# A change to a kernel

A Trainium2 kernel in raw Bass. Each change is traced through the code before it is run; then its result is given, and at the end why.

## The inputs

The reference program's inputs, by name, type and shape:

~~~text
x: float32 [3125, 128]
src: int32 [103125]
dst: int32 [103125]
edge_attr_16: float32 [103125, 16]
edge_weight: float32 [103125]
L0_gnn_W: float32 [128, 128]
L0_gnn_a_src: float32 [128]
L0_gnn_a_dst: float32 [128]
L0_gnn_ln_gamma: float32 [128]
L0_gnn_ln_beta: float32 [128]
L1_gnn_req_emb: float32 [1, 16]
L1_gnn_W1f: float32 [160, 128]
L1_gnn_b1f: float32 [128]
L1_gnn_W2f: float32 [128, 128]
L1_gnn_b2f: float32 [128]
L1_gnn_W1b: float32 [160, 128]
L1_gnn_b1b: float32 [128]
L1_gnn_W2b: float32 [128, 128]
L1_gnn_b2b: float32 [128]
L1_gnn_Wu: float32 [128, 128]
L1_gnn_bu: float32 [128]
L1_gnn_eps: float32 [1]
~~~

## The kernel

This version passes the check below. Parts that the changes do not touch are left out, as marked.

~~~python
from contextlib import ExitStack
import concourse.bass as bass
from concourse import mybir
ALU = mybir.AluOpType
ACT = mybir.ActivationFunctionType
AX = mybir.AxisListType
F32 = mybir.dt.float32
BF16 = mybir.dt.bfloat16
I32 = mybir.dt.int32
I16 = mybir.dt.int16
P = 128
D = 128
N = 3125
R = 125
NB = N // R
NC = NB + 1
E = 103125
EH = (E // 2, E - E // 2)
B = 12
BC = 8
TURN = 24
HT = 17
NT = 2 * HT * TURN
Q = NT // B
HALF = NT // 2
EA = 16
REQ = 16
TN = N + 1
GT = 4
WIN = 64
NPASS = -(-N // WIN)
AW = N + WIN
AWS = N + 144
EPS = 1e-5
SLOPE = 0.2
MAGIC = 12582912.0
FAR = 2.0 ** 110
NEVER = -1.5e38
CH = 5
HB = 3
HW = D + 2
NPA = 6
NQ = 4
TQ = NT // NQ
GD = 6
UE = GD * P
NU = NT // GD
UQ = NU // NQ
STEPS = NU // 2
SQ = STEPS // NQ
WD = 40
K3 = 3 * WD
NPD = -(-N // WD)
NH = N + 25 * P
NR = 4
NHP = 3
R15 = 120
RW = D + 4
ONE, ED, WGT, SLO = D, D + 1, D + 2, D + 3
G0 = 2
SG = 8
ST = SG * G0
TU = 16
NG = SG * TU
SLACK = NG * G0 - TQ
SPARE = (NG * G0 + SLACK) // G0
RR = (SPARE + NC) * G0 * P
LAG = 3
NS = NQ * TU
ROWS = 5
GW = D + 2
QS = 2
QU = QS * UQ
DST, QC = RW, RW + 1
RWA = RW + 1 + D
TS = QS * NG * G0
WS = 144
CT = 4
CS = TS // CT
QB = 4
GB = 3
RANKED = ((0, 3), (3, 7), (7, 10), (10, 13))
FILLED = ((0, 7), (7, 14), (14, 20), (20, 26))
CD = HALF // CT
EB = 3
ROWB = -(-QS * RR * RWA // RW)
# ... lines 87 to 91 left out
WORDS_H = (ROWB + (NQ - QS) * RR) * RW
WORDS_D = WORDS_H + 3 * NH * HW // 2
WORDS_B = WORDS_D + NT * P // 2
WORDS = WORDS_B + 4 * NU
SW = -(-WORDS // (3 * P))
C_ID, C_TRI, C_IOTA = 0, P, 2 * P
C_P = C_IOTA + NG
C_PB = C_P + 1
C_INC = C_PB + 1
C_S3 = C_INC + NB + 1
C_W = C_S3 + TURN
def turn_at(n):
    k = n - SQ - LAG
    if k < 0 or k // SQ >= NQ or k % SQ >= TU:
        return None
    return k // SQ * TU + k % SQ
def step_of(t):
    return SQ + LAG + t // TU * SQ + t % TU
def place(t, c, late):
    return 8 * (step_of(t) + late) + 4 * late + c
def chunk_at(i):
    t = turn_at(i // 8 - (i % 8 >= 4))
    return None if t is None else (t, i % 4, i % 8 >= 4)
LAST = next(n for n in range(1000, 0, -1) if turn_at(n) is not None) + 3
def scattered(q, r):
    return len([u for u in range(UQ * q) if u % NR == r])
def dst_chunk(j):
    d = CD * (j + 1) // CS - 1
    return d if 0 <= j < CS and d >= CD * j // CS else None
def counted_at(n):
    first = sum(7 if k <= 6 else 6 for k in range(1, n))
    many = 0 if n < 1 or n >= SQ else 7 if n <= 6 else 6
    return [(g, g - first < 4) for g in range(first, min(first + many, NT // BC))]
def prepared_at(n):
    q, k = divmod(n - 1, 1 + len(RANKED))
    return (q + 1, k) if n >= 1 and q + 1 < NQ else (None, None)
def build(nc, a, out, scr):
    with ExitStack() as ctx:
        def sb(name, shape, dt):
            return ctx.enter_context(nc.sbuf_tensor(name, shape, dt))
        def sem(name):
            return ctx.enter_context(nc.semaphore(name))
        bank = [ctx.enter_context(nc.psum_tensor(f"bank{i}", [P, 512], F32)) for i in range(8)]
# ... lines 135 to 141 left out
        cst = sb("cst", [P, C_W], F32)
        identb = sb("identb", [P, P], BF16)
        trib = sb("trib", [P, P], BF16)
        nfar = sb("nfar", [P, P], BF16)
        strip = sb("strip", [P, 2 * NC], BF16)
# ... lines 147 to 179 left out
        AR = 27616
# ... lines 181 to 187 left out
        def taker(start=0):
            at[0] = start
            def take(n):
                n += n % 2
                v = arena[:, at[0]:at[0] + n]
                at[0] += n
                assert at[0] <= AR, at[0]
                return v
            return take
# ... lines 197 to 212 left out
        lr_ = take(ST)
        lp = take(3 * ST // 2).bitcast(BF16).rearrange("p (j k) -> p j k", j=3)
        gs = take(ST)
        xs = [take(ST) for _ in range(2)]
# ... lines 217 to 294 left out
        names = (
# ... lines 296 to 299 left out
            "ohl uc rc ev "
            "sb sbc ab oht es e0 lp lt lr xm mxd gd dmd gm grd xsd exd fxd mt mtp mq mbd prb pv zs zdone "
            "wl1 xa xm1 none hn root1 norm1 gam bet exps var2 dev2 root2 norm2 tp1 tc1 pp pca pcd cm u3d onesr "
            "ea addh msg ohd pso nextw q1 q2 hf out0 outd outs fld spturn").split()
# ... lines 304 to 317 left out
        def ring(t, c, late):
            return bank[2 + place(t, c, late) % 3][0:R, :]
        def tables(k, g):
            return 16 * ((k == 0) + sum(min(2, NB - 2 * q_) for q_ in range(g) if q_ % 3 == k))
        def table_out(eng, copy, q_):
            name, nb = "pca" if q_ < NPA else "pcd", min(2 * q_ + 2, NB) - 2 * q_
            both = bank[2 + q_ % 2][0:R, 0:2 * D * nb].rearrange("p (b h d) -> p b h d", h=2, d=D)
            eng.wait_ge(s["pp"], q_ + 1)
            copy(ptab[:, 2 * q_:2 * q_ + nb, 0:D], both[:, :, 0, :]).then_inc(s[name], 1)
            if q_ >= 3:
                eng.wait_ge(s_pst[q_ % 3], tables(q_ % 3, q_))
            copy(pout[q_ % 3][0:R, 0:D * nb].rearrange("p (b d) -> p b d", d=D), both[:, :, 1, :]).then_inc(s[name], 1)
        def table_is_out(eng, q_):
            if q_ < NPA:
                eng.wait_ge(s["pca"], 2 * (q_ + 1))
            else:
                eng.wait_ge(s["pcd"], 2 * (q_ + 1 - NPA))
        def loads_before(r):
            return len(range(r, NS, ROWS))
        def src_read(t):
            return t + 1 + min(t + 1, QS * TU)
# ... lines 339 to 378 left out
            def fill(q, blocks):
                h, w = (0, RWA) if q < QS else (1, RW)
                sp.wait_ge(s["fl"], q + 1)
                for k in blocks:
                    v = sp.value_load(fillr[0:1, q, k:k + 1], min_val=0, max_val=2 * RR - G0 * P)
                    sp.dma_start(rec[h][bass.ds(v, G0 * P), :].rearrange("(t p) w -> p t w", p=P),
                                 fillrow[:, 0:w].rearrange("p (o w) -> p o w", o=1).to_broadcast([P, G0, w])
                                 ).then_inc(s_fill[q], 16)
            def fill_rest(q, piece):
                m = SLACK // len(FILLED)
                h, w = (0, RWA) if q < QS else (1, RW)
                v = sp.value_load(fillr[0:1, q, 32 + NB:32 + NB + 1], min_val=0, max_val=2 * RR - SLACK * P)
                sp.dma_start(rec[h][bass.ds(v + m * P * piece, m * P), :].rearrange("(t p) w -> p t w", p=P),
                             fillrow[:, 0:w].rearrange("p (o w) -> p o w", o=1).to_broadcast([P, m, w])
                             ).then_inc(s["zps"], 16)
# ... lines 394 to 396 left out
            def window(u):
                b = sp.value_load(ubase[0:1, u:u + 1], min_val=0, max_val=N - 1)
                with sp.Fori(0, passes) as kp:
                    sp.wait_ge(s_use[u % NR], passes * (u // NR) + kp + 1)
                    sp.dma_start(hwin[u % NR], hrow[bass.ds(b * 3 + kp * K3, K3), :]).then_inc(s_hw[u % NR], 16)
            def dst_rows(d):
                if d >= 2:
                    sp.wait_ge(s["ohl"], 2 * (d - 1))
                sp.dma_start(dring[d % 2], drow[2 * d:2 * d + 2, :].rearrange("(o u) e -> o (u e)", o=1)
                             .to_broadcast([K3, 2 * UE])).then_inc(s_dr[d % 2], 16)
# ... lines 407 to 420 left out
            def edge_columns(n):
                if n >= 2:
                    sp.wait_ge(s["ea"], 2 * (n - 1))
                sp.dma_start(eat[n % 2][1:EA + 1, :], a["eaT"][1:EA + 1, 2 * UE * n:2 * UE * (n + 1)]
                             ).then_inc(s_ld[n % 2], 16)
# ... lines 426 to 453 left out
            def row(name):
                return a[name].rearrange("(o p) -> o p", o=1)
            def col(name):
                return a[name].rearrange("(p o) -> p o", o=1)
# ... lines 458 to 477 left out
            def edge_rows(kp, i):
                if i >= QB:
                    sp.wait_ge(s["mxd"], kp * CS + (4 * NS + 2 * (i - QB) + 2))
                q, k = i // (NG * G0 // 8), i % (NG * G0 // 8)
                sp.dma_start(qrow[i % QB], rec[0][RR * q + 8 * P * k:RR * q + 8 * P * (k + 1), QC:QC + D].rearrange(
                    "(k p) w -> p k w", p=P)).then_inc(s_rows[i % QB], 16)
            def edge_columns_of(kp, e):
                if e >= 2:
                    sp.wait_ge(s["ea"], kp * CD + (QU + EB * (e - 1)))
                sp.dma_start(eat[e % 2][1:EA + 1, :], a["eaT"][1:EA + 1, HALF * P + 2 * UE * e:HALF * P + 2 * UE * (e + 1)]
                             ).then_inc(s_ld[e % 2], 16)
# ... lines 489 to 513 left out
            def link(ins):
                n_piece[0] += 1
                ins.then_inc(s["hn"], 1)
                pool.wait_ge(s["hn"], n_piece[0])
# ... lines 518 to 550 left out
            def rest(k):
                bl = slice(CH * k, CH * (k + 1))
                y = yb[:, CH * D * k:CH * D * (k + 1)].rearrange("p (b d) -> p b d", d=D)
                no = den[0:R, CH * k:CH * (k + 1)].rearrange("p (b o) -> p b o", o=1).to_broadcast([R, CH, D])
                pool.tensor_tensor(y, hs[0:R, bl, 0:D], no, ALU.mult).then_inc(s["hn"], 1)
                pool.wait_ge(s["hn"], n_piece[0] + 2 * k + 1)
                pool.tensor_tensor(y, y, h0[:, bl, :], ALU.add).then_inc(s["hn"], 1)
            def plus_beta(k):
                y = ya[:, CH * D * k:CH * D * (k + 1)].rearrange("p (b d) -> p b d", d=D)
                be = gbc[0:R, D:2 * D].rearrange("p (o d) -> p o d", o=1).to_broadcast([R, CH, D])
                pool.wait_ge(s["gam"], k + 1)
                pool.tensor_tensor(y, y, be, ALU.add).then_inc(s["bet"], 1)
# ... lines 563 to 584 left out
        def _(act):
            n_step = [0]
            def link(ins):
                n_step[0] += 1
                ins.then_inc(s["asteps"], 1)
                act.wait_ge(s["asteps"], n_step[0])
            act.wait_ge(s["cst"], 16)
            act.copy(identb[:, :], ident).then_inc(s["asteps"], 1)
            act.copy(trib[:, :], tri).then_inc(s["asteps"], 1)
            act.activation(nfar[:, :], ident, ACT.Copy, scale=-FAR).then_inc(s["asteps"], 1)
            act.activation(hilo[0:32, :], ident[0:32, 0:NC], ACT.Copy, scale=float(P)).then_inc(s["asteps"], 1)
# ... lines 596 to 608 left out
            def h_out(g):
                b0, b1 = HB * g, min(HB * g + HB, NB)
                act.wait_ge(s["hp"], g + 1)
                act.copy(hs[0:R, b0:b1, :].rearrange("p b w -> p (b w)"),
                         bank[6 + g % 2][0:R, 0:HW * (b1 - b0)]).then_inc(s["hcp"], 1)
                if g >= NHP:
                    act.wait_ge(s_hst[g % NHP], 32 * (g // NHP))
                act.copy(hp3[g % NHP][0:R, 0:b1 - b0, 0, :],
                         bank[6 + g % 2][0:R, 0:HW * (b1 - b0)].rearrange("p (b w) -> p b w", w=HW)).then_inc(s["hpc"], 1)
            def h_stored(g):
                b0, b1 = HB * g, min(HB * g + HB, NB)
                act.wait_ge(s["h3"], g + 1)
                rows_of = hrow[3 * R * b0:3 * R * b1, :].rearrange("(b r j) c -> r b (j c)", r=R, j=3)
                for r0, r1 in ((0, R15), (R15, R)):
                    act.dma_start(rows_of[r0:r1], hp3[g % NHP][r0:r1, 0:b1 - b0, :, :].rearrange("p b j c -> p b (j c)")
                                  ).then_inc(s_hst[g % NHP], 16)
# ... lines 625 to 650 left out
            def edges_out(u):
                act.wait_ge(s["ea"], u + 1)
                for b in range(2):
                    act.copy(recr[u % NR][:, 3 * b:3 * b + 3, QC:QC + D],
                             bank[b][:, 0:3 * D].rearrange("p (k w) -> p k w", w=D)).then_inc(s["msg"], 1)
            def count_group(g, n_a):
                act.wait_ge(s["rels"], 2)
                if n_a:
                    act.wait_ge(s["oha"], n_a)
                for k in range(BC):
                    act.activation(sqr[:, k, :], iota[:, 0:R], ACT.Square, scale=-1.0,
                                   bias=crd[:, BC * g + k:BC * g + k + 1]).then_inc(s["sqm"], 1)
                act.wait_ge(s["sqm"], BC * (n_a + 1))
                if g >= 4:
                    act.wait_ge(s["cntd"], g - 3)
                act.activation(ohr[g % 4], sqr, ACT.Relu, scale=-1.0, bias=onesf[:, 0:1]).then_inc(s["oha"], 1)
            n_a = [0]
            def src_column(t):
                act.wait_ge(s_rows[t % ROWS], 16 * (t // ROWS + 1))
                if t < QS * TU:
                    act.copy(dsts[:, ST * t:ST * (t + 1)], rows[t % ROWS][:, :, DST]).then_inc(s["sb"], 1)
                    act.copy(slos[:, ST * t:ST * (t + 1)], rows[t % ROWS][:, :, SLO]).then_inc(s["sb"], 1)
                else:
                    if t >= QS * TU + 2:
                        act.wait_ge(s["sbc"], 4 * (t - 1))
                    act.copy(sbf[t % 2], rows[t % ROWS][:, :, SLO]).then_inc(s["sb"], 1)
# ... lines 677 to 696 left out
            def logit_row(t):
                act.wait_ge(s["lt"], t + 1)
                if t:
                    act.wait_ge(s["xm"], 4 * t)
                act.copy(lrow[0:3 * ST, :], bank[6][0:3 * ST, P:2 * P]).then_inc(s["lr"], 1)
            def factors(t):
                act.wait_ge(s["dmd"], t + 1)
                if t >= 2:
                    act.wait_ge(s["zs"], SG * (t - 1))
                act.activation(fc[t % 2], dm[t % 2], ACT.Exp).then_inc(s["fxd"], 1)
            def weights(t):
                act.wait_ge(s["xsd"], t + 1)
                if t >= 2:
                    act.wait_ge(s["prb"], SG * (t - 1))
                act.activation(ex[t % 2], xs[t % 2], ACT.Exp).then_inc(s["exd"], 1)
# ... lines 712 to 744 left out
            def less_one(k):
                v = xagain[:, CH * D * k:CH * D * (k + 1)]
                act.activation(v, v, ACT.Copy, bias=-1.0).then_inc(s["xm1"], 1)
            def norm1(k):
                for b in range(CH * k, CH * (k + 1)):
                    act.activation(ya[:, D * b:D * (b + 1)], ya[:, D * b:D * (b + 1)], ACT.Identity,
                                   scale=rs1[0:R, b:b + 1], bias=nm1[0:R, b:b + 1]).then_inc(s["norm1"], 1)
            def exps(k):
                act.wait_ge(s["bet"], k + 1)
                w = slice(CH * D * k, CH * D * (k + 1))
                act.activation(yb[:, w], ya[:, w], ACT.Exp).then_inc(s["exps"], 1)
            def norm2(k):
                act.wait_ge(s["root2"], 1 if k < 3 else 2)
                for b in range(CH * k, CH * (k + 1)):
                    act.activation(yc[:, D * b:D * (b + 1)], h0[:, b, :], ACT.Relu, scale=rs2[0:R, b:b + 1],
                                   bias=nm2[0:R, b:b + 1]).then_inc(s["norm2"], 1)
            ngh = (NB + 3) // 4
            def transposed(g):
                w = R * (min(4 * g + 4, NB) - 4 * g)
                act.wait_ge(s["tp1"], g + 1)
                act.copy(h1T[:, R * 4 * g:R * 4 * g + w], bank[g % 2][:, 0:w]).then_inc(s["tc1"], 1)
            def table(g):
                for q_ in range(2 * g, min(2 * g + 2, NPA)):
                    table_out(act, act.copy, q_)
            for k in range(NB // CH):
                less_one(k)
            act.wait_ge(s["root1"], 1)
            act.activation(rs1[0:R, 0:NB], rs1[0:R, 0:NB], ACT.Sqrt).then_inc(s["root1"], 1)
            act.wait_ge(s["root1"], 3)
            for k in range(NB // CH):
                norm1(k)
                if k >= 2:
                    exps(k - 2)
            exps(NB // CH - 2)
            exps(NB // CH - 1)
            g = 0
            for k in range(NB // CH):
                if k in (0, 2):
                    b = slice(0, 3 * CH) if k == 0 else slice(3 * CH, NB)
                    act.wait_ge(s["var2"], 3 if k == 0 else NB // CH)
                    act.activation(rs2[0:R, b], rs2[0:R, b], ACT.Sqrt).then_inc(s["dev2"], 1)
                norm2(k)
                while g < ngh and min(4 * g + 4, NB) <= CH * (k + 1):
                    transposed(g)
                    if g:
                        table(g - 1)
                    g += 1
            table(ngh - 1)
            for g in range(ngh):
                w = D * (min(4 * g + 4, NB) - 4 * g)
                act.wait_ge(s["q1"], g + 1)
                act.copy(xagain[:, 4 * D * g:4 * D * g + w], bank[4 + g % 2][0:R, 0:w]).then_inc(s["q2"], 1)
            act.wait_ge(s["bases"], 2)
            passes = act.value_load(npass[0:1, 0:1], min_val=1, max_val=NPASS)
            with act.Fori(0, passes) as kp:
                for j in range(CS + 2):
                    if j < CS:
                        act.wait_ge(s["sbc"], kp * CS + (4 * NS + j + 1))
                        if j >= 2:
                            act.wait_ge(s["oht"], kp * CS + (4 * NS + j - 1))
                        act.activation(distc[j % 2], bank[2 + j % 2][0:R, :], ACT.Abs, bias=niota[0:R, :]
                                       ).then_inc(s["ab"], 1)
                        act.wait_ge(s["ab"], kp * CS + (4 * NS + j + 1))
                        if j >= 2:
                            act.wait_ge(s["xm"], kp * CS + (4 * NS + j - 1))
                        act.activation(ohtf[j % 2], distc[j % 2], ACT.Relu, scale=-1.0, bias=onesf[0:R, 0:1]
                                       ).then_inc(s["oht"], 1)
                    d = dst_chunk(j)
                    if d is not None:
                        act.wait_ge(s["addh"], kp * CD + (d + 1))
                        act.activation(pred[d % EB], pred[d % EB], ACT.Relu).then_inc(s["msg"], 1)
                    if 0 <= j - 1 < CS:
                        act.wait_ge(s["mxd"], kp * CS + (4 * NS + j))
                        act.activation(pres[(j - 1) % 2], pres[(j - 1) % 2], ACT.Relu).then_inc(s["exd"], 1)
                act.wait_ge(s["fld"], (kp + 1) * CD)
                act.wait_ge(s["zs"], (kp + 1) * TS + SG * NS)
                act.sem_inc(s["spturn"], 1)
        @block.tensor
        def _(pe):
            pe.wait_ge(s["cst"], 16)
            def column_counts(q):
                for k in range(NC):
                    pe.wait_ge(s["mask"], NC * q + k + 1)
                    mm = pe.matmul(bank[6][0:NC, 0:TQ], strip[:, NC - 1 - k:2 * NC - 1 - k], masks[:, k, :],
                                   start=(k == 0), stop=(k == NC - 1))
                mm.then_inc(s["colc"], 1)
                pe.wait_ge(s["tl"], q + 1)
                pe.matmul(bank[2][0:NC, 4:5], tri[0:NC, 0:NC], small[0:NC, 32:33], start=True, stop=True
                          ).then_inc(s["st"], 1)
                pe.wait_ge(s["fr"], q + 1)
                pe.matmul(bank[2][0:1, 32:32 + NC], small[0:NC, 36:37], ident[0:NC, 0:NC], start=True, stop=True)
                pe.matmul(bank[2][0:1, 64:64 + NC], small[0:NC, 37:38], ident[0:NC, 0:NC], start=True, stop=True
                          ).then_inc(s["frp"], 1)
            def ranks(q, pairs):
                pe.wait_ge(s["sk"], q + 1)
                for m in pairs:
                    n_ = NC // 2 * q + m
                    if n_ >= 3:
                        pe.wait_ge(s["mul"], n_ - 2)
                    for k in (2 * m, 2 * m + 1):
                        o = bank[3 + n_ % 3][:, TQ * (k % 2):TQ * (k % 2 + 1)]
                        pe.matmul(o, hilo[0:64, k:k + 1].to_broadcast([64, P]), sk, start=True, stop=False)
                        mm = pe.matmul(o, trib[:, :], masks[:, k, :], start=False, stop=True)
                    mm.then_inc(s["rk"], 1)
            def part_tables(q):
                pe.wait_ge(s["ge"], q + 1)
                pe.matmul(bank[5][0:R, 0:NG], onesf[0:NB, 0:R], ge[0:NB, :], start=True, stop=True)
                for j in range(3):
                    mm = pe.matmul(bank[5][0:R, NG * (j + 1):NG * (j + 2)], estp[0:NB, j, :], ob[0:NB, :],
                                   start=True, stop=True)
                if q:
                    mm = pe.matmul(bank[4][0:NG, 0:NG], lastb[0:NC, q - 1, :], ob[0:NC, :], start=True, stop=True)
                mm.then_inc(s["tb"], 1)
            pe.wait_ge(s["consts"], 1)
            column_counts(0)
            pe.wait_ge(s["wl"], 64)
            pe.matmul(bank[0][:, 0:2], wt[:, 0:D], wt[:, 2 * D:2 * D + 2], start=True, stop=True).then_inc(s["wa"], 1)
            pe.wait_ge(s["wl1"], 16 * 7)
            pe.wait_ge(s["zpd"], 2)
            pe.matmul(bank[1][0:1, 0:2 * D], wt[0:REQ, 2 * D + 2:2 * D + 3], wt[0:REQ, 3 * D:5 * D], start=True, stop=False)
            pe.matmul(bank[1][0:1, 0:2 * D], onesf[0:1, 0:1], wt[0:1, 5 * D:7 * D], start=False, stop=True
                      ).then_inc(s["wa"], 1)
            ranks(0, range(NC // 2))
            pe.wait_ge(s["wac"], 2)
            def h_rows(g):
                b0, b1 = HB * g, min(HB * g + HB, NB)
                pe.wait_ge(s["tcp"], g + 1)
                if g == 0:
                    pe.wait_ge(s["sk"], 1)
                if g >= 2:
                    pe.wait_ge(s["hpc"], g - 1)
                for b in range(b0, b1):
                    mm = pe.matmul(bank[6 + g % 2][0:R, HW * (b - b0):HW * (b - b0 + 1)],
                                   h0T[g % 2][:, R * (b - b0):R * (b - b0 + 1)], wt[:, D:2 * D + 2],
                                   start=True, stop=True)
                mm.then_inc(s["hp"], 1)
            for k in range(ng_h + 1):
                if k < ng_h:
                    b0, b1 = HB * k, min(HB * k + HB, NB)
                    pe.wait_ge(s["norm"], b1)
                    if k >= 2:
                        pe.wait_ge(s["tcp"], k - 1)
                    for b in range(b0, b1):
                        mm = pe.transpose(bank[k % 2][:, R * (b - b0):R * (b - b0 + 1)], h0[:, b, :], ident[0:R, 0:R])
                    mm.then_inc(s["tpd"], 1)
                if k >= 1:
                    h_rows(k - 1)
            pe.wait_ge(s["tcp"], ng_h)
            pe.wait_ge(s["hpc"], ng_h)
            pe.wait_ge(s["bases"], 1)
            passes = pe.value_load(npass[0:1, 1:2], min_val=1, max_val=NPD)
            def unit_rows(u):
                r = u % NR
                if 0 < u <= QU:
                    pe.wait_ge(s["msg"], 2 * u)
                elif u:
                    pe.wait_ge(s["ev"], 2 * u)
                for b in range(2):
                    pe.matmul(bank[b][:, 3 * HW:3 * HW + 1], zrow[0:1, 0:P], zrow[0:1, 0:1], start=True, stop=False)
                with pe.Fori(0, passes) as kp:
                    pe.wait_ge(s_hw[r], (passes * (u // NR) + kp + 1) * 16)
                    pe.wait_ge(s_oh[r], passes * (u // NR) + kp + 1)
                    for k in range(GD):
                        mm = pe.matmul(bank[k // 3][:, HW * (k % 3):HW * (k % 3 + 1)], ohd[r][:, P * k:P * (k + 1)],
                                       hwin[r], start=False, stop=False)
                    mm.then_inc(s_use[r], 1)
                for b in range(2):
                    mm = pe.matmul(bank[b][:, 3 * HW:3 * HW + 1], zrow[0:1, 0:P], zrow[0:1, 0:1], start=False, stop=True)
                mm.then_inc(s["uc"], 1)
            def unit_edges(u):
                n = u // 2
                pe.wait_ge(s_ld[n % 2], 16 * (n // 2 + 1))
                pe.wait_ge(s["ev"], 2 * u + 2)
                for k in range(GD):
                    mm = pe.matmul(bank[k // 3][:, D * (k % 3):D * (k % 3 + 1)],
                                   eat[n % 2][:, UE * (u % 2) + P * k:UE * (u % 2) + P * (k + 1)],
                                   wt[:, 5 * D:6 * D], start=True, stop=True)
                mm.then_inc(s["ea"], 1)
            counts = bank[7][0:R, 0:2 * NB]
            n_v = [0, 0]
            def count_group(g, mine):
                if mine:
                    n_v[0] += 1
                    pe.wait_ge(s["ohv"], n_v[0])
                else:
                    n_v[1] += 1
                    pe.wait_ge(s["oha"], n_v[1])
                pe.wait_ge(s["ohb"], g + 1)
                for k in range(BC):
                    mm = pe.matmul(counts, ohr[g % 4][:, k, :], ohb[g % 4][:, k, :], start=(g == 0 and k == 0),
                                   stop=(g == NT // BC - 1 and k == BC - 1))
                mm.then_inc(s["cntd"], 1)
            def ring_free(i):
                i -= 3
                while i >= 0 and chunk_at(i) is None:
                    i -= 3
                if i >= 0:
                    t, c, late = chunk_at(i)
                    if late:
                        pe.wait_ge(s["mxd"], 4 * t + c + 1)
                    else:
                        pe.wait_ge(s["ab"], 4 * t + c + 1)
            def spread(t, c):
                pe.wait_ge(s["sb"], src_read(t))
                ring_free(place(t, c, 0))
                o = ring(t, c, 0)
                sc = slos[:, ST * t:ST * (t + 1)] if t < QS * TU else sbf[t % 2]
                for k in range(4):
                    mm = pe.matmul(o[:, P * k:P * (k + 1)], sc[:, 4 * c + k:4 * c + k + 1].to_broadcast([P, R]),
                                   identb[:, :], start=True, stop=True)
                mm.then_inc(s["sbc"], 1)
            def src_terms(t, c):
                q, i = t // TU, t % TU
                pe.wait_ge(s["oht"], 4 * t + c + 1)
                if c == 0 and t:
                    pe.wait_ge(s["e0"], t)
                for k in range(4 * c, 4 * c + 4):
                    mm = pe.matmul(bank[6][:, 3 * k:3 * k + 3], oht[t % 2][:, P * k:P * (k + 1)],
                                   esp[:, q, :, SG * i + k // G0], start=True, stop=True)
                if c == 3:
                    mm.then_inc(s["es"], 1)
            def transposed(t):
                pe.wait_ge(s["lp"], t + 1)
                if t:
                    pe.wait_ge(s["lr"], t)
                pe.matmul(bank[6][0:3 * ST, P:2 * P], lp.rearrange("p j k -> p (j k)"), identb[:, :],
                          start=True, stop=True).then_inc(s["lt"], 1)
            def masked(t, c):
                pe.wait_ge(s["ab"], 4 * t + c + 1)
                pe.wait_ge(s["lr"], t + 1)
                ring_free(place(t, c, 1))
                o = ring(t, c, 1)
                pe.matmul(o, nfar[0:R, 0:R], dist[t % 2][:, 512 * c:512 * (c + 1)], start=True, stop=False)
                for k in range(4):
                    mm = pe.matmul(o[:, P * k:P * (k + 1)], sel3[:, 4 * c + k:4 * c + k + 1].to_broadcast([P, R]),
                                   lrow[:, :], start=False, stop=(k == 3))
                mm.then_inc(s["xm"], 1)
            def own_maxima(t):
                pe.wait_ge(s["gd"], t + 1)
                if t:
                    pe.wait_ge(s["grd"], t)
                for k in range(ST):
                    mm = pe.matmul(bank[6][:, 64 + 3 * k:67 + 3 * k], oht[t % 2][:, P * k:P * (k + 1)],
                                   gp[t % 2][:, :, k // G0], start=True, stop=True)
                mm.then_inc(s["gm"], 1)
            def maxima_before(q):
                pe.wait_ge(s["grd"], TU * q)
                pe.transpose(bank[6][0:NG, 256:256 + R], mall[0:R, q - 1, 1:NG + 1], ident[0:R, 0:R]).then_inc(s["mt"], 1)
                pe.wait_ge(s["mtp"], q)
                for j in range(3):
                    mm = pe.matmul(bank[6][0:R, 384:384 + NG], mpc[:, j, :], same[:, q - 1, :], start=(j == 0), stop=(j == 2))
                mm.then_inc(s["mq"], 1)
                pe.wait_ge(s["mbd"], q)
            def products(t, g):
                pe.wait_ge(s["prb"], SG * t + g + 1)
                if SG * t + g >= 2:
                    pe.wait_ge(s["zs"], SG * t + g - 1)
                o = bank[5 + 2 * (g % 2)][0:R, 0:D + 1]
                for k in (2 * g, 2 * g + 1):
                    mm = pe.matmul(o, prob[:, k, :], rows[t % ROWS][:, k, 0:D + 1], start=(k % 2 == 0), stop=(k % 2 == 1))
                mm.then_inc(s["pv"], 1)
            for n in range(LAST):
                ta, tb, td = turn_at(n), turn_at(n - 1), turn_at(n - 2)
                for c in range(4):
                    if ta is not None:
                        spread(ta, c)
                    if c == 0 and n > SQ and 2 * n - 1 < QU:
                        unit_edges(2 * n - 1)
                    if n < STEPS and c == 1:
                        unit_rows(2 * n)
                    if tb is not None and c == 1:
                        transposed(tb)
                    if c == 1 and n < SQ:
                        for g, mine in counted_at(n - 1)[4:]:
                            count_group(g, mine)
                    if td is not None and c >= 2:
                        products(td, c - 2)
                for c in range(4):
                    if tb is not None:
                        masked(tb, c)
                    if td is not None:
                        products(td, c + 2)
                    if ta is not None:
                        src_terms(ta, c)
                if 2 * n < QU:
                    unit_edges(2 * n)
                for g, mine in counted_at(n)[0:2]:
                    count_group(g, mine)
                if td is not None:
                    products(td, 6)
                    products(td, 7)
                if tb is not None:
                    own_maxima(tb)
                if n < STEPS:
                    unit_rows(2 * n + 1)
                if tb is not None and tb % TU == TU - 1 and tb + 1 < NS:
                    maxima_before(tb // TU + 1)
                q, k = prepared_at(n)
                if k == 0:
                    column_counts(q)
                if k:
                    ranks(q, range(*RANKED[k - 1]))
                if n == SQ - 1:
                    pe.wait_ge(s["est"], 1)
                    pe.transpose(bank[2][0:NB, 128:128 + R], small[0:R, 128:128 + NB], ident[0:R, 0:R]
                                 ).then_inc(s["est"], 1)
                    for q in range(NQ):
                        part_tables(q)
                if n < SQ:
                    unit_edges(2 * n + 1)
                for g, mine in counted_at(n)[2:4 if n < SQ - 1 else None]:
                    count_group(g, mine)
                if n == STEPS + 4:
                    pe.wait_ge(s["tl"], NQ + 1)
                    pe.wait_ge(s["ev"], 2 * NU)
                    for b, v in enumerate((dsts, dreal)):
                        for c in range(TS // P):
                            mm = pe.transpose(bank[b][:, P * c:P * (c + 1)], v[:, P * c:P * (c + 1)], ident[:, :])
                    mm.then_inc(s["st"], 1)
                if n == STEPS + 6:
                    pe.wait_ge(s["tl"], NQ + 2)
                    for c in range(TS // P):
                        pe.matmul(bank[0][:, P * c:P * (c + 1)], small[:, 44 + c:45 + c].to_broadcast([P, P]), ident[:, :],
                                  start=True, stop=True)
                        mm = pe.matmul(bank[1][0:1, P * c:P * (c + 1)], small[:, 48 + c:49 + c], ident[:, :],
                                       start=True, stop=True)
                    mm.then_inc(s["st"], 1)
                if n == SQ - 1:
                    pe.wait_ge(s["cntc"], 1)
                    pe.transpose(bank[2][0:2 * NB, 256:256 + R], small[0:R, 64:64 + 2 * NB], ident[0:R, 0:R]
                                 ).then_inc(s["cntc"], 1)
            pe.wait_ge(s["wl1"], 16 * 19)
            pe.wait_ge(s["zdone"], 1)
            pe.matmul(bank[7][:, 0:D], wt[:, 2 * D:3 * D], wt[:, 4 * D:5 * D], start=True, stop=True)
            pe.matmul(bank[7][:, D:2 * D], wt[:, 3 * D:4 * D], wt[:, 4 * D:5 * D], start=True, stop=True)
            pe.matmul(bank[7][0:2, 2 * D:3 * D], small[:, 1:3], wt[:, 4 * D:5 * D], start=True, stop=True
                      ).then_inc(s["cm"], 1)
            ngh = (NB + 3) // 4
            for g in range(ngh):
                b0, b1 = 4 * g, min(4 * g + 4, NB)
                pe.wait_ge(s["norm2"], b1)
                for b in range(b0, b1):
                    mm = pe.transpose(bank[g % 2][:, R * (b - b0):R * (b - b0 + 1)], yc[:, D * b:D * (b + 1)],
                                      ident[0:R, 0:R])
                mm.then_inc(s["tp1"], 1)
                pe.wait_ge(s["tc1"], g + 1)
                for b in range(b0, b1):
                    if b % 2 == 0 and b >= 4:
                        table_is_out(pe, b // 2 - 2)
                    mm = pe.matmul(bank[2 + b // 2 % 2][0:R, 2 * D * (b % 2):2 * D * (b % 2 + 1)],
                                   h1T[:, R * b:R * (b + 1)], wt[:, 0:2 * D], start=True, stop=True)
                    if b % 2 == 1 or b == NB - 1:
                        mm.then_inc(s["pp"], 1)
            pe.wait_ge(s["u3d"], 1)
            for b in range(NB):
                g = b // 4
                if b % 4 == 0 and g >= 2:
                    pe.wait_ge(s["q2"], g - 1)
                o = bank[4 + g % 2][0:R, D * (b % 4):D * (b % 4 + 1)]
                pe.matmul(o, h1T[:, R * b:R * (b + 1)], w2u[:, 2 * D:3 * D], start=True, stop=False)
                mm = pe.matmul(o, cntT[:, R * b:R * (b + 1)], u3[0:3, 0:D], start=False, stop=True)
                if b % 4 == 3 or b == NB - 1:
                    mm.then_inc(s["q1"], 1)
            table_is_out(pe, NPA - 1)
            table_is_out(pe, (NB + 1) // 2 - 1)
            pe.wait_ge(s["q2"], ngh)
            pe.wait_ge(s["bases"], 2)
            passes = pe.value_load(npass[0:1, 0:1], min_val=1, max_val=NPASS)
            with pe.Fori(0, passes) as kp:
                for j in range(CS + 2):
                    if 0 <= j - 1 < CS:
                        q, g = CT * (j - 1) // (NG * G0), CT * (j - 1) % (NG * G0) // G0
                        at_row = [pe.alloc_register(f"at{j}_{k}") for k in range(CT // G0)]
                        pe.load(at_row, offs[0:1, q, g:g + CT // G0])
                        row_at = [bass.RuntimeValue.of_register_unchecked(r, min_val=0, max_val=NB * GW) for r in at_row]
                    if j < CS:
                        if j >= 2:
                            pe.wait_ge(s["ab"], kp * CS + (4 * NS + j - 1))
                        for k in range(CT):
                            t = CT * j + k
                            mm = pe.matmul(bank[2 + j % 2][0:R, P * k:P * (k + 1)],
                                           slos[:, t:t + 1].to_broadcast([P, R]), identb[:, :], start=True, stop=True)
                        mm.then_inc(s["sbc"], 1)
                    d = dst_chunk(j)
                    if d is not None:
                        e = d // EB
                        pe.wait_ge(s_ld[e % 2], kp * (16 * (CD // EB // 2)) + 16 * (QU // 4 + e // 2 + 1))
                        if d:
                            pe.wait_ge(s["addh"], kp * CD + d)
                        for k in range(CT):
                            mm = pe.matmul(bank[0][:, P * k:P * (k + 1)],
                                           eat[e % 2][:, P * (CT * (d % EB) + k):P * (CT * (d % EB) + k + 1)],
                                           wt[:, 6 * D:7 * D], start=True, stop=True)
                        mm.then_inc(s["ea"], 1)
                    if 0 <= j - 1 < CS:
                        i = j - 1
                        pe.wait_ge(s["oht"], kp * CS + (4 * NS + i + 1))
                        if i >= 2:
                            pe.wait_ge(s["mxd"], kp * CS + (4 * NS + i - 1))
                        for k in range(CT):
                            mm = pe.matmul(bank[4 + i % 2][:, P * k:P * (k + 1)], ohtf[i % 2][:, P * k:P * (k + 1)],
                                           zacc[0:R, bass.ds(row_at[k // G0], D)], start=True, stop=True)
                        mm.then_inc(s["xm"], 1)
                    d = dst_chunk(j - 1)
                    if d is not None:
                        pe.wait_ge(s["msg"], kp * CD + (2 * QU + d + 1))
                        pe.wait_ge(s["ohd"], kp * CD + (d + 1))
                        if d:
                            pe.wait_ge(s["fld"], kp * CD + d)
                        for k in range(CT):
                            mm = pe.matmul(bank[1][:, 0:WIN], pred[d % EB][:, P * k:P * (k + 1)], ohd1[d % EB][:, k, :],
                                           start=(k == 0), stop=(k == CT - 1))
                        mm.then_inc(s["pso"], 1)
                    if 0 <= j - 2 < CS:
                        i = j - 2
                        pe.wait_ge(s["exd"], kp * CS + (NS + i + 1))
                        pe.wait_ge(s["prb"], kp * CS + (SG * NS + i + 1))
                        for k in range(CT):
                            if i and k % 2 == 0:
                                pe.wait_ge(s["zs"], kp * TS + (SG * NS + CT * (i - 1) + k + 2))
                            mm = pe.matmul(bank[6 + k // 2][:, WS * (k % 2):WS * (k % 2 + 1)],
                                           pres[i % 2][:, P * k:P * (k + 1)], ohs[i % 2][:, k, :], start=True, stop=True)
                            if k % 2 == 1:
                                mm.then_inc(s["pv"], 1)
                pe.wait_ge(s["fld"], (kp + 1) * CD)
                pe.wait_ge(s["zs"], (kp + 1) * TS + SG * NS)
# ... lines 1171 to 1181 left out
        def _(dve):
            n_step = [0]
            def link(ins):
                n_step[0] += 1
                ins.then_inc(s["dsteps"], 1)
                dve.wait_ge(s["dsteps"], n_step[0])
            def signal(name, ins):
                link(ins)
                dve.sem_inc(s[name], 1)
            def divmod_r(v, t, b, r):
                link(dve.tensor_scalar(t, v, 0.5, 1.0 / R, ALU.add, ALU.mult))
                link(dve.tensor_scalar(t, t, -0.5, MAGIC, ALU.add, ALU.add))
                link(dve.tensor_scalar(b, t, -MAGIC, None, ALU.add))
                link(dve.scalar_tensor_tensor(r, b, -float(R), v, ALU.mult, ALU.add))
            def floor_div(v, t, by):
                link(dve.tensor_scalar(t, v, 1.0 / by, -(by - 1) / (2.0 * by), ALU.mult, ALU.add))
                link(dve.tensor_scalar(t, t, MAGIC, -MAGIC, ALU.add, ALU.add))
# ... lines 1199 to 1213 left out
            def block_masks(q):
                w = slice(TQ * q, TQ * (q + 1))
                link(dve.tensor_copy(cf, col_i[:, w]))
                divmod_r(cf, ct, cbq, rec2[:, w, 1])
                for k in range(NC):
                    dve.tensor_scalar(masks[:, k, :], cbq, float(k), None, ALU.is_equal).then_inc(s["mask"], 1)
# ... lines 1220 to 1330 left out
            def unit_windows(u):
                r = u % NR
                if u % 2 == 0:
                    dve.wait_ge(s_dr[u // 2 % 2], 16 * (u // 4 + 1))
                with dve.Fori(0, passes) as kp:
                    dve.wait_ge(s_use[r], passes * (u // NR) + kp + 1)
                    dve.tensor_scalar(ohd[r], dring[u // 2 % 2][:, UE * (u % 2):UE * (u % 2 + 1)],
                                      kcol[0:K3, bass.ds(kp, 1)], bcol[0:K3, u:u + 1], ALU.subtract, ALU.is_equal
                                      ).then_inc(s_oh[r], 1)
                dve.wait_ge(s_oh[r], passes * (u // NR + 1))
                dve.sem_inc(s["ohl"], 1)
            def dst_columns():
                link(dve.tensor_copy(cfd, col_i[:, NT:2 * NT]))
                divmod_r(cfd, crd, cbd, crd)
                hb = cbd[:, HALF:NT]
                link(dve.tensor_scalar(hb, hb, float(NB), None, ALU.add))
            def pads_out():
                signal("rels", dve.tensor_tensor(rel[:, HALF:NT].rearrange("p (g k) -> p g k", k=GT),
                                                 cfd[:, HALF:NT].rearrange("p (g k) -> p g k", k=GT),
                                                 winb[:, HALF // GT:NT // GT].rearrange("p (g o) -> p g o", o=1)
                                                 .to_broadcast([P, HALF // GT, GT]), ALU.subtract))
                link(dve.tensor_scalar(cfd, col_i[:, 0:NT], float(N), 1000.0, ALU.is_equal, ALU.mult))
                link(dve.tensor_tensor(cbd, cbd, cfd, ALU.add))
                signal("rels", dve.tensor_copy(srcg[:, :], col_i[:, HALF:NT]))
            def count_group(g, mine):
                if g >= 4:
                    dve.wait_ge(s["cntd"], g - 3)
                if mine:
                    dve.tensor_tensor(
                        ohr[g % 4], iota[:, 0:R].rearrange("p (o r) -> p o r", o=1).to_broadcast([P, BC, R]),
                        crd[:, BC * g:BC * (g + 1)].rearrange("p (b o) -> p b o", o=1).to_broadcast([P, BC, R]),
                        ALU.is_equal).then_inc(s["ohv"], 1)
                dve.tensor_tensor(
                    ohb[g % 4], iota[:, 0:2 * NB].rearrange("p (o k) -> p o k", o=1).to_broadcast([P, BC, 2 * NB]),
                    cbd[:, BC * g:BC * (g + 1)].rearrange("p (b o) -> p b o", o=1).to_broadcast([P, BC, 2 * NB]),
                    ALU.is_equal).then_inc(s["ohb"], 1)
            def logits(t):
                rw = rows[t % ROWS]
                dve.wait_ge(s["es"], t + 1)
                signal("e0", dve.tensor_reduce(ee, bank[6][:, 0:3 * ST].rearrange("p (k j) -> p k j", j=3), AX.X, ALU.add))
                link(dve.tensor_tensor(ee, ee, rw[:, :, ED], ALU.add))
                link(dve.scalar_tensor_tensor(lk, ee, SLOPE, ee, ALU.mult, ALU.max))
                l = lg[t % 2]
                link(dve.tensor_tensor(l, lk, rw[:, :, WGT], ALU.mult))
                if t:
                    dve.wait_ge(s["lt"], t)
                link(dve.tensor_copy(lp[:, 0, :], l))
                link(dve.tensor_tensor(lr_, l, lp[:, 0, :], ALU.subtract))
                link(dve.tensor_copy(lp[:, 1, :], lr_))
                dve.tensor_tensor(lp[:, 2, :], lr_, lp[:, 1, :], ALU.subtract).then_inc(s["lp"], 1)
            def chunk_maxima(t, c):
                dve.wait_ge(s["xm"], 4 * t + c + 1)
                dve.tensor_reduce(mx[:, 2 * c:2 * c + 2], ring(t, c, 1).rearrange("p (g e) -> p g e", g=2),
                                  AX.X, ALU.max).then_inc(s["mxd"], 1)
# ... lines 1385 to 1437 left out
            def maxima_before(q):
                dve.wait_ge(s["mt"], q)
                mt = bank[6][:, 256:256 + R]
                link(dve.tensor_copy(mpc[:, 0, :], mt))
                link(dve.tensor_tensor(mres, mt, mpc[:, 0, :], ALU.subtract))
                link(dve.tensor_copy(mpc[:, 1, :], mres))
                signal("mtp", dve.tensor_tensor(mpc[:, 2, :], mres, mpc[:, 1, :], ALU.subtract))
                dve.wait_ge(s["mq"], q)
                signal("mbd", dve.tensor_copy(mbef, bank[6][0:R, 384:384 + NG]))
            def below_maxima(t):
                dve.wait_ge(s["gm"], t + 1)
                signal("grd", dve.tensor_reduce(gs, bank[6][:, 64:64 + 3 * ST].rearrange("p (k j) -> p k j", j=3),
                                                AX.X, ALU.add))
                if t >= 2:
                    dve.wait_ge(s["exd"], t - 1)
                dve.tensor_tensor(xs[t % 2], lg[t % 2], gs, ALU.subtract).then_inc(s["xsd"], 1)
# ... lines 1454 to 1531 left out
            def bc(v, d):
                return v.rearrange("p (b o) -> p b o", o=1).to_broadcast([R, CH, d])
            def chunk(v, k):
                return v[:, CH * D * k:CH * D * (k + 1)]
            def by_block(v):
                return v.rearrange("p (b d) -> p b d", d=D)
            def stats(k, v):
                for b in range(CH * k, CH * (k + 1)):
                    dve.bn_stats(st2[0:R, b, :], v(b)).then_inc(s["dsteps"], 1)
                n_step[0] += CH
                dve.wait_ge(s["dsteps"], n_step[0])
                for b in range(CH * k, CH * (k + 1)):
                    dve.bn_aggr(mv2[0:R, b, :], st2[0:R, b, :]).then_inc(s["dsteps"], 1)
                n_step[0] += CH
                dve.wait_ge(s["dsteps"], n_step[0])
            def ratio(k):
                bl = slice(CH * k, CH * (k + 1))
                link(dve.tensor_tensor(by_block(chunk(ya, k)), z3[:, bl, 0:D], bc(dinv[:, bl], D), ALU.mult))
                dve.wait_ge(s["hn"], 6 * ng_h + 2 * (k + 1))
                link(dve.tensor_tensor(chunk(ya, k), chunk(ya, k), chunk(yb, k), ALU.add))
                stats(k, lambda b: ya[:, D * b:D * (b + 1)])
            def elu(k):
                dve.wait_ge(s["exps"], k + 1)
                dve.wait_ge(s["xm1"], k + 1)
                link(dve.scalar_tensor_tensor(chunk(yb, k), chunk(yb, k), 1.0, chunk(xagain, k), ALU.min, ALU.add))
                link(dve.scalar_tensor_tensor(h0[:, CH * k:CH * (k + 1), :].rearrange("p b d -> p (b d)"),
                                              chunk(ya, k), 0.0, chunk(yb, k), ALU.max, ALU.add))
                stats(k, lambda b: h0[:, b, :])
                b = slice(CH * k, CH * (k + 1))
                signal("var2", dve.tensor_scalar(rs2[0:R, b], mv2[0:R, b, 1], EPS, None, ALU.add))
            def scale2(n, b):
                dve.wait_ge(s["dev2"], n)
                link(dve.reciprocal(rs2[0:R, b], rs2[0:R, b]))
                signal("root2", dve.scalar_tensor_tensor(nm2[0:R, b], mv2[0:R, b, 0], -1.0, rs2[0:R, b],
                                                         ALU.mult, ALU.mult))
            def times_gamma(k):
                y = by_block(chunk(ya, k))
                dve.wait_ge(s["norm1"], CH * (k + 1))
                signal("gam", dve.tensor_tensor(
                    y, y, gbc[0:R, 0:D].rearrange("p (o d) -> p o d", o=1).to_broadcast([R, CH, D]), ALU.mult))
# ... lines 1572 to 1601 left out
                def dst_added(d):
                    t0 = HALF + CT * d
                    if d >= EB:
                        dve.wait_ge(s["pso"], kp * CD + (d - EB + 1))
                    dve.tensor_tensor(ohd1[d % EB], iota[:, 0:WIN].rearrange("p (o w) -> p o w", o=1).to_broadcast([P, CT, WIN]),
                                      rel[:, t0:t0 + CT].rearrange("p (k o) -> p k o", o=1).to_broadcast([P, CT, WIN]),
                                      ALU.is_equal).then_inc(s["ohd"], 1)
                    dve.wait_ge(s["ea"], kp * CD + (QU + d + 1))
                    g = d // 2
                    dve.wait_ge(s_g1[g % GB], kp * (16 * BC * (CD // 2 // GB)) + 16 * BC * (g // GB + 1))
                    dve.tensor_tensor(pred[d % EB], bank[0][:, :], g1[g % GB][:, CT * D * (d % 2):CT * D * (d % 2 + 1)],
                                      ALU.add).then_inc(s["addh"], 1)
                names = [0]
                def loaded(v, n):
                    regs = [dve.alloc_register(f"at{names[0]}_{k}") for k in range(n)]
                    names[0] += 1
                    dve.load(regs, v)
                    return [bass.RuntimeValue.of_register_unchecked(r, min_val=0, max_val=N) for r in regs]
                def dst_flushed(d, o):
                    dve.wait_ge(s["pso"], kp * CD + (d + 1))
                    if d:
                        dve.wait_ge(s["fld"], kp * CD + d)
                    w = accT[1][:, bass.ds(o, WIN)]
                    dve.tensor_tensor(w, w, bank[1][:, 0:WIN], ALU.add).then_inc(s["fld"], 1)
                def src_added(i):
                    if i >= 2:
                        dve.wait_ge(s["pv"], kp * (2 * CS) + (SG * NS + 2 * (i - 1)))
                    dve.tensor_tensor(ohs[i % 2], iotaw[:, :].rearrange("p (o w) -> p o w", o=1).to_broadcast([P, CT, WS]),
                                      dsts[:, CT * i:CT * (i + 1)].rearrange("p (k o) -> p k o", o=1).to_broadcast([P, CT, WS]),
                                      ALU.is_equal).then_inc(s["prb"], 1)
                    l = i // 2
                    dve.wait_ge(s["xm"], kp * CS + (4 * NS + i + 1))
                    dve.wait_ge(s_rows[l % QB], kp * (16 * (CS // 2 // QB)) + 16 * (loads_before(l % QB) + l // QB + 1))
                    dve.tensor_tensor(pres[i % 2], bank[4 + i % 2][:, :],
                                      qrow[l % QB][:, CT * (i % 2):CT * (i % 2 + 1), :].rearrange("p k w -> p (k w)"),
                                      ALU.add).then_inc(s["mxd"], 1)
                def src_flushed(i, o):
                    for k in range(CT):
                        t = CT * i + k
                        dve.wait_ge(s["pv"], kp * (2 * CS) + (SG * NS + 2 * i + k // 2 + 1))
                        if t:
                            dve.wait_ge(s["zs"], kp * TS + (SG * NS + t))
                        w = accT[0][:, bass.ds(o[k], WS)]
                        dve.tensor_tensor(w, w, bank[6 + k // 2][:, WS * (k % 2):WS * (k % 2 + 1)], ALU.add
                                          ).then_inc(s["zs"], 1)
# ... lines 1647 to 1676 left out
def _lay(inputs):
    import numpy as np
    def slots(v, pad):
        halves = [v[:EH[0]], v[EH[0]:]]
        room = HT * TURN * P
        if pad is None:
            return np.concatenate([np.pad(x, (0, room - len(x)), mode="edge") for x in halves])
        return np.concatenate([np.pad(x, (0, room - len(x)), constant_values=pad) for x in halves])
# ... lines 1685 to 1701 left out
    cst[:3 * TURN, C_S3:] = np.tile(np.eye(TURN), (3, 1))
# ... lines 1703 to 1710 left out
def kernel(**inputs):
# ... lines 1712 to 1717 left out
    for name, v in _lay(inputs).items():
        v = _np.ascontiguousarray(v)
        arrays[f"in_{name}"] = v
        args[name] = nc.dram_tensor(f"in_{name}", v.shape, _mybir.dt.from_np(v.dtype), kind="ExternalInput").ap()
    out = nc.dram_tensor("out_x", (N, D), F32, kind="ExternalOutput").ap()
    scratch = {
        "rec": nc.dram_tensor("scr_rec", (P * SW, 3), F32).ap(),
        "H": nc.dram_tensor("scr_H", (N, D), F32).ap(),
        "PP": nc.dram_tensor("scr_PP", (2 * TN, D), F32).ap(),
        "base": nc.dram_tensor("scr_base", (2, NT // GT), F32).ap(),
        "cnt": nc.dram_tensor("scr_cnt", (2 * N,), F32).ap(),
# ... lines 1729 to 1733 left out
~~~

## The check

Each version is built for the chip and then run in the instruction-level simulator with its race detector on. The run must end, and the outputs must be finite and agree with the reference within bounds. A version can fail by a data race, a semaphore race, a deadlock, NaN or inf, wrong values, a read of memory that it has not written, or a refusal by the build. The simulator fills memory that was never written with NaN and refuses most reads of bytes that still belong to an earlier tile. The race detector takes semaphore waits and drains, with what follows from them, as order. Queue order serves between TensorE's matmuls and transposes, except in the row-tile case below; on another engine it does not order a compute instruction's write after an earlier compute instruction's read, whatever the distance. It also counts as data races, when nothing orders them, two engines on one PSUM bank and 32-partition quadrant, reads included; two matmuls from different row tiles of one tiling mode into one bank and quadrant; and two Pool instructions in which different Q7 cores both read or both write the same 16 partitions, the cores being counted from each operand's start partition. A wait on an engine's compute instruction covers its earlier compute instructions. Most reads of SBUF or PSUM bytes last written under another tensor's name are refused, padding included.

## Change 1, to the kernel above

~~~diff
--- before.py
+++ after.py
@@ -964,9 +964,11 @@
                 if c == 3:
                     mm.then_inc(s["es"], 1)
             def transposed(t):
-                pe.wait_ge(s["lp"], t + 1)
                 if t:
                     pe.wait_ge(s["lr"], t)
+                for _ in range(8):
+                    pe.matmul(bank[6][:, 384:512], identb[:, :], trib[:, :], start=True, stop=True)
+                pe.wait_ge(s["lp"], t + 1)
                 pe.matmul(bank[6][0:3 * ST, P:2 * P], lp.rearrange("p j k -> p (j k)"), identb[:, :],
                           start=True, stop=True).then_inc(s["lt"], 1)
             def masked(t, c):
~~~

### Trace

1. The diff has one hunk, in the TensorE helper `transposed(t)`. The wait on `lp >= t + 1` moves down. Eight matmuls are added before it, writing `bank[6][:, 384:512]` on all 128 partitions, with `identb` stationary and `trib` moving. The wait on `lr >= t` (skipped at t = 0) stays above them. No increment changes.

2. Are the operands legal? Both are BF16 [128, 128] in SBUF. The output is 128 fp32 columns, bytes 1536 to 2048 of one 2 KiB bank. `identb` and `trib` are written by ACT at the start and never rewritten in the printed lines; `ranks` already used `trib`. This is legal.

3. Do the junk values destroy live data? Turn data in bank 6 are columns 0:48 (`src_terms`), 64:112 (`own_maxima`) and 128:256 (`transposed`). `maxima_before` uses 256:381 and 384:512, and ends with `pe.wait_ge(s["mbd"], q)`, after DVE has copied `mbef`. `column_counts` runs for n = 1, 6 and 11, while turn 0 starts at n = 20. No live column is overwritten.

4. Does `start=True` break an open accumulation? It clears the written-bits of bank 6. `src_terms`, `own_maxima` and the transpose are single matmuls with start and stop. The j = 0..2 chain in `maxima_before` runs uninterrupted on the queue. No group is open at `transposed`. Values are safe.

5. Who else touches bank 6 at that moment? The Trainium skill's PSUM page says that collisions go by bank and 32-partition quadrant, whatever the columns, so disjoint columns are no shelter. Readers on other engines:
   - DVE `logits(t)`: waits `es >= t + 1`, reads 0:48, signals `e0`, and ends with the `lp` increment.
   - DVE `below_maxima(t-1)`: waits `gm >= t`, reads 64:112, signals `grd`.
   - ACT `logit_row(t-1)`: reads 128:256, signals `lr`.

   The last is covered by the remaining `lr` wait. The first was covered by `lp`, since that increment follows the `e0` reduce in the same chain.

6. First trip, t = 0. `step_of(0)` = 20. At n = 20 `src_terms(0, 3)` raises `es` to 1 and DVE may begin its reduce. At n = 21 `transposed(0)` runs at c = 1 with no `lr` wait. In between come unit and spread waits. `ev` or `s_oh` might cover the reduce, but `unit_out` and the DVE schedule are left out, so this trip stays open.

7. A later trip without units: STEPS = 68. Take t = 50: `step_of(50)` = 20 + 51 + 2 = 73, so `transposed(50)` runs at n = 74. `src_terms(50, 3)` at n = 73 raises `es` to 51. PE waits met after it:
   - `products(48, 6)` and `(48, 7)`: `prb` of turn 48, and older `zs`.
   - `own_maxima(49)`: `gd >= 50`, `grd >= 49`. It then raises `gm` to 50.
   - n = 74, `spread(51, 0)`: `sb >= src_read(51)`; `place` = 592, minus 3 is 589, which is turn 49, chunk 1, late: `mxd >= 198`.
   - `spread(51, 1)`: 590 gives `mxd >= 199`.
   - `transposed(50)`: `lr >= 50`.

   There is no `unit_rows`, since n >= 68, and no `unit_edges`. 49 % 16 = 1, so there is no `maxima_before`.

8. Does any of these order the DVE reads? `grd` = 50 comes after `gm` = 50, which PE raises only after the `gd`, `prb` and `grd` waits. The later `mxd >= 198` and `199` concern turn 49's chunk maxima, which `gd` of turn 49 should already follow. None directly proves `below_maxima(49)`. `e0` = 51 is first asked for by `src_terms(51, 0)`, after `transposed(50)`. `grd >= 50` is first asked for by `own_maxima(50)`, later still.

9. Could `sb` carry the order through ACT? `src_column(51)` waits for its row load and `sbc >= 4 * 50`, both meetable well before turn 50's reduce. It would help only if ACT placed it behind a wait on `xsd` or the like; that schedule is left out, but the two-deep `sbf` suggests it runs ahead.

10. Other effects: the counts of `lp`, `lr` and `lt` are unchanged, and the new matmuls need nothing from a later instruction, so no deadlock or semaphore race follows. `masked` and `src_terms` still come after the `lp` wait through queue order.

11. Ranking: the leading fault is a PE write of bank 6, all quadrants, unordered with DVE's `e0` reduce of the same turn, and with the `grd` reduce of the turn before. The hoisted matmuls are meant to fill exactly the time in which DVE works on those logits. The remaining doubt is an indirect order in the left-out schedules. The forecast is a data race by PSUM bank conflict.

Verdict before the run: it fails with a data race (chance of passing: 8 in 100).

### Result

The version failed with a data race.

~~~text
PsumBankConflict: PSUM bank conflict (core 0): PE WRITE(bank6) and the earlier DVE READ(bank6) both use PSUM bank 6, partitions 0-31, and nothing orders them: the earlier instruction is DVE instruction #622 and engine PE is only synchronized with DVE instructions through #621.
Prior Instruction I-41240 : DVE TensorReduce wait:S[s_es]>=1 out=[dt.float32@arena_set+25544:[[27616, 128], [1, 16]]] in=[dt.float32@bank6_set:[[512, 128], [3, 16], [1, 3]]] op=AluOpType.add axis=AxisListType.X  update:S[s_dsteps]++1
Current Instruction I-20811 :  PE Matmult out=[dt.float32@bank6_set+384:[[512, 128], [1, 128]]] in=[dt.bfloat16@trib_set:[[128, 128], [1, 128]], dt.bfloat16@identb_set:[[128, 128], [1, 128]]] start_tensor_calc=True stop_tensor_calc=True tile_size=(128, 128) tile_position=(0, 0) 
~~~

## Trying a fix

Step 6 left this trip open, and step 8 names its missing signal: DVE #622 is the reduce behind `es >= 1` in `logits(0)`, while PE knows DVE through #621. The write at `bank6_set+384` needs `e0 >= t + 1`, which keeps it ahead of `lp`.

~~~diff
--- before.py
+++ after.py
@@ -967,4 +967,5 @@
                 if t:
                     pe.wait_ge(s["lr"], t)
+                pe.wait_ge(s["e0"], t + 1)
                 for _ in range(8):
                     pe.matmul(bank[6][:, 384:512], identb[:, :], trib[:, :], start=True, stop=True)
~~~

`e0` rises once per turn, after the reduce has completed, so the wait closes this pair. It needs nothing beyond what the later `lp` wait needs, so no deadlock should follow. The `grd` reduce of the turn before was safe against the old transpose; if `lp` gave that order, it likely precedes `logits(t)` whole, and `e0` covers it too. Remaining risk: a bank 6 reader in left-out lines that only `lp` covered. Chance of passing: 91 in 100.

The patched version passed the check.

The run confirms that the pair in the message is ordered and that no other conflict shows, though the patched version was not run on a chip. It cures the fault: the eight matmuls may no longer overlap the `e0` reduce, but still may overlap the rest of `logits(t)` before `lp`. The forecast inferred an order for the `grd` reduce from left-out lines; the pass is consistent with it but does not show which wait supplies it.

## Why change 1 failed

The deciding rule goes by PSUM bank and 32-partition quadrant, reads included; the check states it, and the Trainium skill's PSUM page gives it for the chip. Before the change, `pe.wait_ge(s["lp"], t + 1)` stood before the PE write in `transposed(t)`, and DVE raises `lp` only after its reads of bank 6 in `logits(t)`.

A chip would be harmed whenever the two overlap: that page measured a TensorE write against a VectorE read on one bank and quadrant as `PSUM_COLLISION`, with colliding reads mostly returning wrong data. Whether this pair overlaps in time on a chip was not run.

The trace in hindsight. Step 5 decided it, by setting the readers of bank 6 against the moved `lp` wait and dismissing disjoint columns. Steps 3 and 7 hold when recounted.

Step 6 left turn 0 open because `ev` or `s_oh` might cover the reduce; the message settles that they do not. The failure is met at the first trip, before the turn 50 worked out in steps 7 and 8.

Steps 6, 8 and 9 rested on left-out lines; the `sbf` inference about ACT running ahead is a guess. The second pair in step 11, the `grd` reduce of the turn before, is not shown by the message. The patched version passes with no `grd` wait at this place, so once `e0` is waited for, the check finds that pair ordered. Whether it already was in the failing version was not shown.

To carry over. When TensorE writes are moved ahead of a semaphore wait, list every other engine's read or write of the same PSUM bank and quadrant that the wait had covered, whatever the columns, starting with the first trip, where conditional waits are skipped.
